# Re-timing the attention and FFN slot pipeline: deferred evacuations, split weight-piece transposes and a reordered start-up

A Trainium2 kernel in raw Bass, reviewed for correctness before it was run.

## The reference

~~~python
import numpy as np
import jax
import jax.numpy as jnp
def _softmax(x, axis=-1):
    return jax.nn.softmax(x, axis=axis)
def _gelu(x):
    return jax.nn.gelu(x, approximate=True)
def _silu(x):
    return jax.nn.silu(x)
def _sigmoid(x):
    return jax.nn.sigmoid(x)
def _layernorm(x, axis=-1, eps=1e-05):
    m = jnp.mean(x, axis=axis, keepdims=True)
    v = jnp.var(x, axis=axis, keepdims=True)
    return (x - m) / jnp.sqrt(v + eps)
def _scatter_add(tgt, idx, src, axis=0):
    return tgt.at[idx].add(src)
def _segment_sum(src, seg, n):
    return jax.ops.segment_sum(src, seg, n)
kernel_name = 'mk_xattn_ffn_d1_seqx_r2_732648'
def setup_inputs(seed: int=0):
    np.random.seed(seed)
    _w = jnp.asarray
    def _rec_inputs():
        import jax
        import jax.numpy as jnp
        _rk = jax.random.key(seed)
        x = -0.0002928 + 1 * jax.random.normal(jax.random.fold_in(_rk, 1), (8, 512, 512), jnp.float32)
        _lenS = 512 - jax.random.randint(jax.random.fold_in(_rk, 7), (8,), 0, max(1, 512 // 4) + 1, jnp.int32)
        _lenS2 = 120 - jax.random.randint(jax.random.fold_in(_rk, 8), (8,), 0, max(1, 120 // 4) + 1, jnp.int32)
        _ctx_1024P = jax.random.normal(jax.random.fold_in(_rk, 11), (8, 16, 512), jnp.float32)
        _ctx_1024c = jax.random.dirichlet(jax.random.fold_in(_rk, 511), 0.3 * jnp.ones((16,), jnp.float32), (8, 120))
        _ctx_1024t = jnp.einsum('bsk,bkd->bsd', _ctx_1024c, _ctx_1024P)
        _ctx_1024t = _ctx_1024t * jax.lax.rsqrt(jnp.mean(jnp.square(_ctx_1024t)) + 1e-12) * 0.953939
        ctx_1024 = -1.39393e-06 + 0.999914 * (_ctx_1024t + 0.3 * jax.random.normal(jax.random.fold_in(_rk, 611), (8, 120, 512), jnp.float32))
        _validS = jnp.arange(512)[None, :] < _lenS[:, None]
        _validS2 = jnp.arange(120)[None, :] < _lenS2[:, None]
        _causal = jnp.tril(jnp.ones((512, 512), dtype=bool))
        mask_Bx1xSxS2_ik1 = jnp.where(jnp.broadcast_to(_validS2[:, None, None, :], (8, 1, 512, 120)), 1, 0).astype(jnp.int32)
        return (x, ctx_1024, mask_Bx1xSxS2_ik1)
    x, ctx_1024, mask_Bx1xSxS2_ik1 = _rec_inputs()
    def _L0_xattn_setup():
        import jax, jax.numpy as jnp
        import numpy as np
        D_MODEL = 512
        H = 16
        D_K = D_MODEL // H
        B, S = (2, 1024)
        key = jax.random.key(seed)
        ks = jax.random.split(key, 13)
        scale = 1.0 / np.sqrt(D_MODEL)
        mk = lambda k: jax.random.normal(k, (D_MODEL, D_MODEL), dtype=jnp.float32) * scale
        return {'q': jax.random.normal(ks[0], (B, S, D_MODEL), dtype=jnp.float32), 'k': jax.random.normal(ks[1], (B, S, D_MODEL), dtype=jnp.float32), 'v': jax.random.normal(ks[2], (B, S, D_MODEL), dtype=jnp.float32), 'mask': jax.random.randint(ks[3], (B, 1, S, S), 0, 2, dtype=jnp.int32), 'wq': mk(ks[4]), 'bq': jnp.zeros((D_MODEL,), jnp.float32), 'wk': mk(ks[5]), 'bk': jnp.zeros((D_MODEL,), jnp.float32), 'wv': mk(ks[6]), 'bv': jnp.zeros((D_MODEL,), jnp.float32), 'wo': mk(ks[7]), 'bo': jnp.zeros((D_MODEL,), jnp.float32)}
    _L0_xattn_all = _L0_xattn_setup()
    _L0_xattn_in = {k: v for k, v in _L0_xattn_all.items() if k in ('wq', 'bq', 'wk', 'bk', 'wv', 'bv', 'wo', 'bo')}
    del _L0_xattn_all
    def _L0_ffn_setup():
        import jax, jax.numpy as jnp
        import numpy as np
        EPS = 1e-05
        def rmsnorm(x):
            return x * jax.lax.rsqrt(jnp.mean(x * x, axis=-1, keepdims=True) + EPS)
        def act_quant(x):
            scale = 127.0 / jnp.clip(jnp.max(jnp.abs(x), axis=-1, keepdims=True), 1e-05)
            q = jnp.clip(jnp.round(x * scale), -128.0, 127.0) / scale
            return x + jax.lax.stop_gradient(q - x)
        def weight_quant(w):
            scale = 1.0 / jnp.clip(jnp.mean(jnp.abs(w)), 1e-05)
            q = jnp.clip(jnp.round(w * scale), -1.0, 1.0) / scale
            return w + jax.lax.stop_gradient(q - w)
        def bitlinear(x, w, b):
            xq = act_quant(rmsnorm(x))
            wq = weight_quant(w)
            return jnp.einsum('bsd,fd->bsf', xq, wq) + b
        key = jax.random.key(seed)
        k0, k1, k2 = jax.random.split(key, 3)
        B, S, D, F = (2, 4096, 512, 2048)
        x = jax.random.normal(k0, (B, S, D), dtype=jnp.float32)
        w1 = jax.random.normal(k1, (F, D), dtype=jnp.float32) * (1.0 / np.sqrt(D))
        b1 = jnp.zeros((F,), dtype=jnp.float32)
        w2 = jax.random.normal(k2, (D, F), dtype=jnp.float32) * (1.0 / np.sqrt(F))
        b2 = jnp.zeros((D,), dtype=jnp.float32)
        return {'x': x, 'w1': w1, 'b1': b1, 'w2': w2, 'b2': b2}
    _L0_ffn_all = _L0_ffn_setup()
    _L0_ffn_in = {k: v for k, v in _L0_ffn_all.items() if k in ('w1', 'b1', 'w2', 'b2')}
    del _L0_ffn_all
    return {'x': x, 'ctx_1024': ctx_1024, 'mask_Bx1xSxS2_ik1': mask_Bx1xSxS2_ik1, 'L0_xattn_wq': _L0_xattn_in['wq'], 'L0_xattn_bq': _L0_xattn_in['bq'], 'L0_xattn_wk': _L0_xattn_in['wk'], 'L0_xattn_bk': _L0_xattn_in['bk'], 'L0_xattn_wv': _L0_xattn_in['wv'], 'L0_xattn_bv': _L0_xattn_in['bv'], 'L0_xattn_wo': _L0_xattn_in['wo'], 'L0_xattn_bo': _L0_xattn_in['bo'], 'L0_ffn_w1': _L0_ffn_in['w1'], 'L0_ffn_b1': _L0_ffn_in['b1'], 'L0_ffn_w2': _L0_ffn_in['w2'], 'L0_ffn_b2': _L0_ffn_in['b2']}
def reference(x, ctx_1024, mask_Bx1xSxS2_ik1, L0_xattn_wq, L0_xattn_bq, L0_xattn_wk, L0_xattn_bk, L0_xattn_wv, L0_xattn_bv, L0_xattn_wo, L0_xattn_bo, L0_ffn_w1, L0_ffn_b1, L0_ffn_w2, L0_ffn_b2):
    import jax
    import jax.numpy as jnp
    def _L0_xattn_ref(q, k, v, mask, wq, bq, wk, bk, wv, bv, wo, bo):
        import jax, jax.numpy as jnp
        import numpy as np
        D_MODEL = 512
        H = 16
        D_K = D_MODEL // H
        B, S = (2, 1024)
        b, s, _ = q.shape
        def proj(x, w, bias):
            y = x @ w + bias
            return y.reshape(b, -1, H, D_K).transpose(0, 2, 1, 3)
        Q = proj(q, wq, bq)
        K = proj(k, wk, bk)
        V = proj(v, wv, bv)
        scores = jnp.einsum('bhqd,bhkd->bhqk', Q, K) / jnp.sqrt(jnp.float32(D_K))
        scores = jnp.where(mask == 0, jnp.float32(1e-09), scores)
        attn = jax.nn.softmax(scores, axis=-1)
        x = jnp.einsum('bhqk,bhkd->bhqd', attn, V)
        x = x.transpose(0, 2, 1, 3).reshape(b, s, D_MODEL)
        return x @ wo + bo
    def _L0_ffn_ref(x, w1, b1, w2, b2):
        import jax, jax.numpy as jnp
        import numpy as np
        EPS = 1e-05
        def rmsnorm(x):
            return x * jax.lax.rsqrt(jnp.mean(x * x, axis=-1, keepdims=True) + EPS)
        def act_quant(x):
            scale = 127.0 / jnp.clip(jnp.max(jnp.abs(x), axis=-1, keepdims=True), 1e-05)
            q = jnp.clip(jnp.round(x * scale), -128.0, 127.0) / scale
            return x + jax.lax.stop_gradient(q - x)
        def weight_quant(w):
            scale = 1.0 / jnp.clip(jnp.mean(jnp.abs(w)), 1e-05)
            q = jnp.clip(jnp.round(w * scale), -1.0, 1.0) / scale
            return w + jax.lax.stop_gradient(q - w)
        def bitlinear(x, w, b):
            xq = act_quant(rmsnorm(x))
            wq = weight_quant(w)
            return jnp.einsum('bsd,fd->bsf', xq, wq) + b
        h = bitlinear(x, w1, b1)
        h = jax.nn.gelu(h, approximate=False)
        return bitlinear(h, w2, b2)
    x = x + _L0_xattn_ref(_layernorm(x, axis=-1), ctx_1024, ctx_1024, mask_Bx1xSxS2_ik1, L0_xattn_wq, L0_xattn_bq, L0_xattn_wk, L0_xattn_bk, L0_xattn_wv, L0_xattn_bv, L0_xattn_wo, L0_xattn_bo)
    x = x + _L0_ffn_ref(_layernorm(x, axis=-1), L0_ffn_w1, L0_ffn_b1, L0_ffn_w2, L0_ffn_b2)
    return x
_drawn_inputs = setup_inputs
def setup_inputs(seed=0):
    import zlib
    import numpy as np
    out = dict(_drawn_inputs(seed))
    spreads = {'L0_xattn_bq': (0.0, 0.324),
     'L0_xattn_bk': (0.0, 2.0),
     'L0_xattn_bv': (0.0, 0.1),
     'L0_xattn_bo': (0.0, 0.1),
     'L0_ffn_b1': (0.0, 0.1),
     'L0_ffn_b2': (0.0, 0.1)}
    factors = {}
    for name, (base, spread) in spreads.items():
        noise = np.random.default_rng([zlib.crc32(name.encode()), seed]).standard_normal(out[name].shape)
        drawn = base * np.exp(spread * noise) if base else spread * noise
        out[name] = jnp.asarray(drawn.astype(out[name].dtype))
    for name, factor in factors.items():
        out[name] = (out[name] * factor).astype(out[name].dtype)
    return out
~~~

## The kernel before

This version passed the check below.

Parts that the change does not touch are left out, as marked.

~~~python
from contextlib import ExitStack
import concourse.bass as bass
from concourse import mybir
ALU = mybir.AluOpType
ACT = mybir.ActivationFunctionType
F32 = mybir.dt.float32
F32R = mybir.dt.float32r
BF16 = mybir.dt.bfloat16
I32 = mybir.dt.int32
U8 = mybir.dt.uint8
AX_X = mybir.AxisListType.X
P = 128
LN_EPS = 1e-5
RMS_EPS = 1e-5
QUANT_FLOOR = 1e-5
QMAX = 127.0
MASKED_SCORE = 1e-9
H_FLOOR = QUANT_FLOOR * RMS_EPS ** 0.5
Y_FLOOR = QUANT_FLOOR * (RMS_EPS * LN_EPS) ** 0.5
MAGIC = 12582912.0
def xattn_bitffn_kernel(nc, x, ctx_in, mask, wq, bq, wk, bk, wv, bv, wo, bo, w1, b1, w2, b2, out):
    NB, S, D = x.shape
    S2 = ctx_in.shape[1]
    F = w1.shape[0]
    HD = 32
    HG = P // HD
    G = D // P
    T = S // P
    KD = D // P
    KF = F // P
    U = G * T
    CH = 512
    FC = F // CH
    GK = HG * S2
    SCALE = float(HD) ** -0.5
    assert S == CH and D == CH and GK <= CH and T == G and FC == 4 and KF == 16 and NB > 2
    NU = NB * U
    NT = NB * T
    LAG = 3
    LOAD0, BO0, ATT0, WO0, RES0, LN20, RX0 = 2, 5, 7, 8, 9, 10, 11
    UP0, B20, GELU0, SQ0, ABS0, QH0, DOWN0, HF0, YOUT0 = 12, 12, 16, 17, 17, 18, 20, 20, 24
    NSLOT = 4 * (NT - 1) + YOUT0 + 1
    XR = 6
    QR = 6
    def places(a):
        if a == 0:
            return {"c": 5, "v": 5, "k": 6, "kt": 7, "x": {4: (0, 1), 6: (2, 3)}, "mask": 8, "hide": 10, "ctx": 11}
        return {"c": 1, "k": 1, "kt": 3, "v": 5, "x": {2: (0, 1), 6: (2, 3)}, "mask": 4, "hide": 6, "ctx": 7}
    Q_AT = {9: 0, 10: 1, 13: 2, 14: 3}
    FIRST_Q = {0: 1, 1: 2, 2: 3}
    FIRST_V = 3
    STATS_AT = {7: 0, 8: 1, 11: 2, 12: 3}
    def tile_at(n, first):
        k, r = divmod(n - first, FC)
        return k if r == 0 and 0 <= k < NT else None
    PT = [("x", 0, k) for k in range(KD)] + [("c", 0, 0), ("k", 0, 0)]
    AJ = [("q", 0, 0), ("k", 0, 0)]
    for n in range(NSLOT):
        a, u = divmod(n, U)
        more = a + 1 < NB
        at = places(a)
        turned = at["x"].get(u, ()) if more else ()
        if LAG <= n < NU + LAG:
            PT.append(("p", n - LAG, 0))
        if turned:
            PT.append(("x", a + 1, turned[0]))
        if more and u == at["c"]:
            PT.append(("c", a + 1, 0))
        k = tile_at(n, ATT0)
        if k is not None:
            AJ.append(("o", k, 0))
        k = tile_at(n, WO0)
# ... lines 73 to 88 left out
    PT_N = {use: i for i, use in enumerate(PT)}
    AJ_N = {use: i for i, use in enumerate(AJ)}
    PT_ACT = {use: i for i, use in enumerate(use for use in PT if use[0] != "k")}
    AJ_ACT = {use: i for i, use in enumerate(use for use in AJ if use[0] in ("q", "k", "o"))}
    with ExitStack() as stack:
        def sb(name, shape, dt=F32):
            return stack.enter_context(nc.sbuf_tensor(name, shape, dt))
        def psum(name, shape, dt=F32):
            return stack.enter_context(nc.psum_tensor(name, shape, dt))
        def sem(name):
            return stack.enter_context(nc.semaphore(name))
# ... lines 100 to 188 left out
        TURN = (0, 1, 2, 3, 6, 5, 7, 4)
        ROUND_AT = (2, 2, 3, 3, 8, 8, 9, 9)
        TURN_AT = (3, 4, 5, 6, 9, 10, 11, 12)
        SUM_ACT_AT = {0: 2, 2: 4, 5: 6}
        SUM_DVE_AT = {0: 3, 4: 5, 6: 7}
        TOTAL_AT = {1: 0, 7: 1}
        SCALES_AT = {2: 0, 8: 1}
# ... lines 196 to 202 left out
        def _(sp):
# ... lines 204 to 210 left out
            def load_residual(k):
                b, t = divmod(k, T)
                if k == 2:
                    sp.wait_ge(s["wT_full"], 4 * (TURN.index(5) + 1))
                wait(sp, f"out{x2_at(k)}", 16 * (k // XR))
                sp.dma_start(x2[:, x2_at(k)], xt_v[b, t]).then_inc(s[f"res{x2_at(k)}_in"], 16)
            def turn_x(k):
                wait(sp, "qx_ready", k + 1)
                wait(sp, "z_full", FC * (k - 2))
                sp.dma_start_transpose(q_xT[:, k % 3], q_x[:, k % 2]).then_inc(s[f"qxT{k % 3}_in"], 16)
            def turn_h(k):
# ... lines 222 to 228 left out
            def slot(n):
# ... lines 230 to 249 left out
                k = tile_at(n, QH0)
                if k is not None:
                    turn_h(k)
                if a + 1 < NB and u == at["mask"]:
                    wait(sp, "pt_full", PT_N[("k", a + 1, 0)] + 1)
                    sp.dma_start(mask_in, mask_v[a + 1]).then_inc(s["mask_in"], 16)
                if a + 2 < NB and u == 7:
                    wait(sp, "pt_full", PT_N[("x", a + 1, 3)] + 1)
                    sp.dma_start(xn[:], x_v[a + 2]).then_inc(s["x_in"], 16)
                if a + 2 < NB and u == at["ctx"]:
                    wait(sp, "hidden_ready", a + 2)
                    sp.dma_start(ctx_s, ctx_in[a + 2]).then_inc(s["ctx_in"], 16)
            sp.dma_start(xn[:], x_v[0]).then_inc(s["x_in"], 16)
            sp.dma_start(ctx_s, ctx_in[0]).then_inc(s["ctx_in"], 16)
            sp.dma_start(stage.rearrange("p (k n) -> p k n", k=KD), wq.rearrange("(k p) n -> p k n", p=P)
                         ).then_inc(s["wq_in"], 16)
            sp.dma_start(wk_s[:], wk.rearrange("(k p) n -> p k n", p=P)).then_inc(s["wk_in"], 16)
            sp.dma_start(mask0_in, mask_v[0]).then_inc(s["mask_in"], 16)
            for p in range(3):
                load_piece(p)
            sp.dma_start(wv_s[:], wv.rearrange("(k p) n -> p k n", p=P)).then_inc(s["wv_in"], 16)
            load_piece(3)
            wait(sp, "pt_full", PT_N[("x", 0, 3)] + 1)
            sp.dma_start(xn[:], x_v[1]).then_inc(s["x_in"], 16)
            sp.wait_ge(s["wq_split"], 1)
            sp.dma_start(stage.rearrange("p (k n) -> p k n", k=KD), wo.rearrange("(k p) n -> p k n", p=P)
                         ).then_inc(s["wo_in"], 16)
            sp.dma_start(bv_row[:], bv.rearrange("(a d) -> a d", a=1).to_broadcast([S2, D])).then_inc(s["bv_in"], 16)
            wait(sp, "pt_full", PT_N[("k", 0, 0)] + 1)
            sp.dma_start(ctx_s, ctx_in[1]).then_inc(s["ctx_in"], 16)
            load_piece(4)
            for v, dst in ((bo, bo_row), (b1, b1_row), (b2, b2_row)):
                sp.dma_start(dst[:], v.rearrange("(a d) -> a d", a=1).to_broadcast([P, v.shape[0]])
                             ).then_inc(s["bias_in"], 16)
            for n in range(NSLOT):
                slot(n)
            for i in range(XR):
                wait(sp, f"out{i}", 16 * len(range((i - 4) % XR, NT, XR)))
        @block.tensor
        def _(pe):
            def pt_bank(use):
                i = PT_N[use]
                if i >= 2:
                    kind, a, k = PT[i - 2]
                    if kind == "x":
                        wait(pe, "xT_low", KD * a + k + 1)
                    elif kind == "k":
                        wait(pe, "keyT_ready", a + 1)
                    else:
                        wait(pe, "pt_evac", PT_ACT[PT[i - 2]] + 1)
                return ps_t[i % 2]
            def a_bank(use):
                i = AJ_N[use]
                if i >= 1:
# ... lines 304 to 310 left out
                    else:
                        wait(pe, "a_evac", AJ_ACT[AJ[i - 1]] + 1)
                return ps_a
            def product3(bank, k, kinds):
                for i, (w, m) in enumerate(kinds):
                    last = nc.tensor.matmul(bank, w, m, start=(k == 0 and i == 0), stop=(k == KD - 1 and i == 2))
                return last
            def turn_xn(a, k):
                bank = pt_bank(("x", a, k))
                wait(pe, "xn_ready", T * (a + 1))
                for t in range(T):
                    last = nc.tensor.transpose(bank[:, t * P:(t + 1) * P], xn[:, t, k * P:(k + 1) * P], ident[:])
                last.then_inc(s["pt_full"], 1)
            def turn_ctx(a):
                bank = pt_bank(("c", a, 0))
                wait(pe, "ctx_in", 16 * (a + 1))
                for k in range(KD):
                    last = nc.tensor.transpose(bank[:, k * S2:(k + 1) * S2], ctx_s[:, k * P:(k + 1) * P],
                                               ident[0:S2, 0:S2])
                last.then_inc(s["pt_full"], 1)
            def turn_keys(a):
                bank = pt_bank(("k", a, 0))
                wait(pe, "a_evac", AJ_ACT[("k", a, 0)] + 1)
                for g in range(G):
                    last = nc.tensor.transpose(bank[:, g * S2:(g + 1) * S2], ctx_s[:, g * P:(g + 1) * P],
                                               ident[0:S2, 0:S2])
                last.then_inc(s["pt_full"], 1)
            def project_ctx(a, what, w):
                bank = a_bank((what, a, 0))
# ... lines 340 to 342 left out
                last.then_inc(s["a_full"], 1)
            def project_q(a, g):
                bank = a_bank(("q", a, g))
                if g == 0:
                    wait(pe, "xT_low", KD * (a + 1))
                for k in range(KD):
                    wh, wl = wq_h[:, k, g * P:(g + 1) * P], wq_l[:, k, g * P:(g + 1) * P]
# ... lines 350 to 359 left out
            def turn_probs(n):
                bank = pt_bank(("p", n, 0))
                wait(pe, "prob_ready", n + 1)
                for i in range(HG):
                    last = nc.tensor.transpose(bank[0:S2, i * P:(i + 1) * P], prob[:, n % 3, i * S2:(i + 1) * S2],
                                               ident[:])
                last.then_inc(s["pt_full"], 1)
            def attend(k):
                a = k // T
# ... lines 369 to 386 left out
            def ffn_up(k, c):
# ... lines 388 to 393 left out
                else:
                    wait(pe, "z_evac", j - 2)
                    if j <= Z0 + 2:
                        pe.wait_ge(s["exp_done"], NU)
                if c == 0:
                    wait(pe, f"qxT{k % 3}_in", 16 * (k // 3 + 1))
# ... lines 400 to 410 left out
                for f in range(4 * q, 4 * q + 4):
                    last = nc.tensor.matmul(ps_y[:], q_hT[:, k % 2, f], w2T[:, f], start=(f == 0), stop=(f == KF - 1))
                if q == 3:
                    last.then_inc(s["y_full"], 1)
            def total_weights(m):
                pe.wait_ge(s["abs_act"], 2 * (m + 1))
                pe.wait_ge(s["abs_dve"], 2 * (m + 1))
                wait(pe, "wT_act", 8 * m)
                nc.tensor.matmul(ps_z[:, 0:4], ones, w_abs[:, m], start=True, stop=True).then_inc(s["w_sum"], 1)
            def turn_piece(j):
                p = TURN[j]
                if j % 2 == 0:
                    pe.wait_ge(s["w_ready_dve"], j // 2 + 1)
                else:
                    pe.wait_ge(s["w_ready_pool"], j // 2 + 1)
                for q in range(4):
                    if q % 2 == 0:
                        wait(pe, "wT_act", 2 * j + q // 2)
                        bank = ps_z
                    else:
                        wait(pe, "wT_dve", 2 * j + q // 2)
                        bank = ps_y
                    for c in range(4):
                        col = c * D + q * P if p < 4 else (4 * q + c) * P
                        last = nc.tensor.transpose(bank[:, c * P:(c + 1) * P], piece_buf[p][:, col:col + P], ident[:])
                    last.then_inc(s["wT_full"], 1)
            def slot(n):
                a, u = divmod(n, U)
                more = a + 1 < NB
                at = places(a)
                turned = at["x"].get(u, ()) if more else ()
                if n < NU:
                    scores(n)
                if LAG <= n < NU + LAG:
                    turn_probs(n - LAG)
                if turned:
                    turn_xn(a + 1, turned[0])
                if more and u == at["c"]:
                    turn_ctx(a + 1)
                if n in TOTAL_AT:
                    total_weights(TOTAL_AT[n])
                if n in TURN_AT:
                    turn_piece(TURN_AT.index(n))
                if 0 <= n - UP0 < FC * NT:
                    ffn_up((n - UP0) // FC, (n - UP0) % FC)
                k = tile_at(n, ATT0)
                if k is not None:
                    attend(k)
                if 0 <= n - DOWN0 < FC * NT:
                    ffn_down((n - DOWN0) // FC, (n - DOWN0) % FC)
                k = tile_at(n, WO0)
                if k is not None:
                    project_out(k)
                if n in FIRST_Q:
                    project_q(0, FIRST_Q[n])
                if n == FIRST_V:
                    pe.wait_ge(s["wv_in"], 16)
                    project_ctx(0, "v", wv_s)
                if more and u == at["k"]:
                    project_ctx(a + 1, "k", wk_s)
                if more and u == at["v"]:
                    project_ctx(a + 1, "v", wv_s)
                if more and u in Q_AT:
                    project_q(a + 1, Q_AT[u])
                if more and u == at["kt"]:
                    turn_keys(a + 1)
                if turned:
                    turn_xn(a + 1, turned[1])
            pe.wait_ge(s["consts_pool"], 2)
            for k in range(KD):
                turn_xn(0, k)
            turn_ctx(0)
            pe.wait_ge(s["wq_split"], 1)
            project_q(0, 0)
            pe.wait_ge(s["wk_in"], 16)
            project_ctx(0, "k", wk_s)
            turn_keys(0)
            for n in range(NSLOT):
                slot(n)
        @block.scalar
        def _(act):
            def evac_xn(a, k):
                wait(act, "pt_full", PT_N[("x", a, k)] + 1)
                nc.scalar.copy(xnT_h[:, k], ps_t[PT_N[("x", a, k)] % 2][:]).then_inc(s["pt_evac"], 1)
            def evac_ctx(a):
                wait(act, "pt_full", PT_N[("c", a, 0)] + 1)
                nc.scalar.copy(ctxT[:], ps_t[PT_N[("c", a, 0)] % 2][:, 0:KD * S2].rearrange("p (k c) -> p k c", k=KD)
                               ).then_inc(s["pt_evac"], 1)
            def evac_probs(n):
                k, g = divmod(n, G)
                if g == 0 and k > 0:
                    wait(act, "a_full", AJ_N[("o", k - 1, 0)] + 1)
                wait(act, "pt_full", PT_N[("p", n, 0)] + 1)
                nc.scalar.copy(probT[0:S2, g], ps_t[PT_N[("p", n, 0)] % 2][0:S2, :].rearrange("p (h q) -> p h q", h=HG)
                               ).then_inc(s["pt_evac"], 1)
            def evac_q(a, g):
                wait(act, "a_full", AJ_N[("q", a, g)] + 1)
                first = T * a % QR
                whole = min(T, QR - first)
# ... lines 510 to 516 left out
                last.then_inc(s["a_evac"], 1)
            def evac_o(k):
                wait(act, "a_full", AJ_N[("o", k, 0)] + 1)
                nc.scalar.copy(oT_h[:, k % 2], ps_a[:].rearrange("p (g q) -> p g q", g=G)).then_inc(s["a_evac"], 1)
            def evac_keys(a):
                wait(act, "a_full", AJ_N[("k", a, 0)] + 1)
                nc.scalar.copy(ctx_s, ps_a[0:S2, :]).then_inc(s["a_evac"], 1)
            def exps(n):
                wait(act, "sc_max", n + 1)
                if n >= LAG:
                    wait(act, "pt_full", PT_N[("p", n - LAG, 0)] + 1)
                for i in range(HG):
                    last = nc.scalar.activation(prob[:, n % 3, i * S2:(i + 1) * S2],
                                                ps_s[n % 3][:, i * S2:(i + 1) * S2], ACT.Exp,
                                                bias=nmax[:, n % 4, i:i + 1], accum_out=psums[:, n % 4, i:i + 1])
                last.then_inc(s["exp_done"], 1)
            def gelu(k):
                wait(act, "z_evac", FC * (k + 1))
                nc.scalar.activation(hid[:, k % 2], hid[:, k % 2], ACT.Gelu).then_inc(s["gelu_done"], 1)
            def square_h(k):
                wait(act, "gelu_done", k + 1)
                if k > 0:
                    wait(act, f"qhT{(k - 1) % 2}_in", 16 * ((k - 1) // 2 + 1))
                nc.scalar.activation(q_h[:], hid[:, k % 2], ACT.Square, accum_out=hs[:, 0, k % T:k % T + 1]
                                     ).then_inc(s["sq_done"], 1)
            def sum_abs(p):
                act.wait_ge(s[f"piece{p}_in"], 16)
                if p:
                    act.wait_ge(s["abs_act"], p // 2)
                m, j = divmod(p, 4)
                nc.scalar.activation(q_h[:], piece_buf[p], ACT.Abs, accum_out=w_abs[:, m, j:j + 1]
                                     ).then_inc(s["abs_act"], 1)
            def evac_piece(j, q):
                m, r = divmod(TURN[j], 4)
                act.wait_ge(s["wT_full"], 4 * j + q + 1)
                if m == 0:
                    dst, src = w1T[:, q, r * CH:(r + 1) * CH], ps_z[:]
                else:
                    dst = w2T[:, 4 * q:4 * q + 4, r * P:(r + 1) * P]
                    src = ps_z[:].rearrange("p (c d) -> p c d", c=4)
                nc.scalar.activation(dst, src, ACT.Copy, bias=-MAGIC).then_inc(s["wT_act"], 1)
            def slot(n):
                a, u = divmod(n, U)
                more = a + 1 < NB
                at = places(a)
                attended = tile_at(n, ATT0)
                if attended is None and LAG <= n < NU + LAG:
                    evac_probs(n - LAG)
                if more and u == at["c"]:
                    evac_ctx(a + 1)
                if n < NU:
                    exps(n)
                if n in TURN_AT:
                    evac_piece(TURN_AT.index(n), 0)
                    evac_piece(TURN_AT.index(n), 2)
                if attended is not None:
                    evac_o(attended)
                    if n < NU + LAG:
                        evac_probs(n - LAG)
                if n == 1:
                    act.wait_ge(s["wo_in"], 16)
                    nc.scalar.copy(wo_h[:], stage.rearrange("p (k n) -> p k n", k=KD)).then_inc(s["wo_high"], 1)
                k = tile_at(n, SQ0)
                if k is not None:
                    square_h(k)
                if n in FIRST_Q:
                    evac_q(0, FIRST_Q[n])
                if more and u == at["k"]:
                    evac_keys(a + 1)
                if more and u in Q_AT:
                    evac_q(a + 1, Q_AT[u])
                if more and u in at["x"]:
                    evac_xn(a + 1, at["x"][u][0])
                    evac_xn(a + 1, at["x"][u][1])
                if n in SUM_ACT_AT:
                    sum_abs(SUM_ACT_AT[n])
                k = tile_at(n, GELU0)
                if k is not None:
                    gelu(k)
            for v, dst in ((bq, bq_col), (bk, bk_col)):
                act.dma_start(dst[:], v.rearrange("(g p) -> p g", p=P), allow_slow_non_contiguous=True
                              ).then_inc(s["bias_col_in"], 16)
            act.wait_ge(s["wq_in"], 16)
            nc.scalar.copy(wq_h[:], stage.rearrange("p (k n) -> p k n", k=KD)).then_inc(s["wq_high"], 1)
            for k in range(KD):
                evac_xn(0, k)
            evac_ctx(0)
            act.wait_ge(s["bias_ready"], 1)
            evac_q(0, 0)
            evac_keys(0)
            sum_abs(0)
            for n in range(NSLOT):
                slot(n)
        @block.vector
        def _(dve):
            v = nc.vector
            def xT_low(a, k):
                wait(dve, "pt_evac", PT_ACT[("x", a, k)] + 1)
                v.tensor_tensor(xnT_l[:, k], ps_t[PT_N[("x", a, k)] % 2][:], xnT_h[:, k].bitcast(F32), ALU.subtract
                                ).then_inc(s["xT_low"], 1)
            def oT_low(k):
                wait(dve, "a_evac", AJ_ACT[("o", k, 0)] + 1)
                v.tensor_tensor(oT_l[:, k % 2], ps_a[:].rearrange("p (g q) -> p g q", g=G),
                                oT_h[:, k % 2].bitcast(F32), ALU.subtract).then_inc(s["oT_low"], 1)
            def add_bv(a):
                if a == 0:
                    dve.wait_ge(s["bv_in"], 16)
                wait(dve, "a_full", AJ_N[("v", a, 0)] + 1)
                v.tensor_tensor(v_s[:, a % 2], ps_a[0:S2, :], bv_row[:], ALU.add).then_inc(s["v_ready"], 1)
            def add_bk(a):
                wait(dve, "pt_full", PT_N[("k", a, 0)] + 1)
                wait(dve, "k_ready", G * a)
                v.tensor_tensor(keyT[:], ps_t[PT_N[("k", a, 0)] % 2][:, 0:G * S2].rearrange("p (g c) -> p g c", g=G),
                                bk_col[:].unsqueeze(2).to_broadcast([P, G, S2]), ALU.add
                                ).then_inc(s["keyT_ready"], 1)
            def ln1_stats(a, t):
                wait(dve, "x_in", 16 * (a + 1))
                v.bn_stats(out=bn1[:, t], in_=xn[:, t]).then_inc(s["ln1_part"], 1)
                wait(dve, "ln1_part", T * a + t + 1)
                v.bn_aggr(out=mv1[:, t], in_=bn1[:, t]).then_inc(s["ln1_stats"], 1)
            def hide(a, src):
                wait(dve, "mask_in", 16 * (a + 1))
                v.tensor_scalar(hidden_key[:, a % 2], src, 0.0, None, ALU.is_equal).then_inc(s["hidden_ready"], 1)
            def softmax_max(n):
                k, g = divmod(n, G)
# ... lines 642 to 648 left out
                v.tensor_reduce(out=nmax[:, n % 4], in_=sc, op=ALU.max, axis=AX_X, negate=True
                                ).then_inc(s["sc_max"], 1)
            def invert_sums(n):
                wait(dve, "exp_done", n + 1)
                v.reciprocal(pinv[:, n % 4], psums[:, n % 4]).then_inc(s["inv_ready"], 1)
            def residual(k):
                wait(dve, "xres_ready", k + 1)
                wait(dve, "a_full", AJ_N[("w", k, 0)] + 1)
                v.tensor_tensor(x2[:, x2_at(k)], ps_a[:], x2[:, x2_at(k)], ALU.add).then_inc(s["x2_ready"], 1)
            def ln2_scales(k):
                t = k % T
# ... lines 660 to 674 left out
                v.reciprocal(yq[:, 2, t:t + 1], yq[:, 1, t:t + 1]).then_inc(s["y_scales"], 1)
            def evac_up(k, c):
                if c == 0:
                    wait(dve, "qh_ready", k - 1)
                    wait(dve, "ydeq_ready", k + 1)
                wait(dve, "z_full", FC * k + c + 1)
                v.scalar_tensor_tensor(hid[:, k % 2, c * CH:(c + 1) * CH], z_bank(FC * k + c)[:],
                                       y_deq[:, k % 8:k % 8 + 1], b1_row[:, c * CH:(c + 1) * CH], ALU.mult, ALU.add
# ... lines 683 to 693 left out
            def evac_down(k):
# ... lines 695 to 697 left out
                v.scalar_tensor_tensor(x2[:, x2_at(k)], ps_y[:], h_deq[:, k % T:k % T + 1], x2[:, x2_at(k)], ALU.mult,
                                       ALU.add).then_inc(s["y_evac"], 1)
            def weight_scales(m):
                dve.wait_ge(s["w_sum"], m + 1)
# ... lines 702 to 716 left out
            def round_piece(j):
# ... lines 718 to 723 left out
                v.tensor_scalar(piece, piece, MAGIC + 1.0, MAGIC - 1.0, ALU.min, ALU.max
                                ).then_inc(s["w_ready_dve"], 1)
            def evac_piece(j, q):
                m, r = divmod(TURN[j], 4)
                dve.wait_ge(s["wT_full"], 4 * j + q + 1)
                if m == 0:
                    dst, src = w1T[:, q, r * CH:(r + 1) * CH], ps_y[:]
                else:
                    dst = w2T[:, 4 * q:4 * q + 4, r * P:(r + 1) * P]
                    src = ps_y[:].rearrange("p (c d) -> p c d", c=4)
                v.tensor_scalar(dst, src, -MAGIC, None, ALU.add).then_inc(s["wT_dve"], 1)
            def slot(n):
                a, u = divmod(n, U)
                more = a + 1 < NB
                at = places(a)
                k = tile_at(n, YOUT0)
                if k is not None:
                    evac_down(k)
                k = tile_at(n, RES0)
                if k is not None:
                    residual(k)
                if n < NU:
                    softmax_max(n)
                if 0 < n <= NU:
                    invert_sums(n - 1)
                if n in SCALES_AT:
                    weight_scales(SCALES_AT[n])
                if n in TURN_AT:
                    evac_piece(TURN_AT.index(n), 1)
                    evac_piece(TURN_AT.index(n), 3)
                if 0 <= n - UP0 < FC * NT:
                    evac_up((n - UP0) // FC, (n - UP0) % FC)
                k = tile_at(n, ATT0)
                if k is not None:
                    oT_low(k)
                if n == FIRST_V:
                    add_bv(0)
                if more and u == at["v"]:
                    add_bv(a + 1)
                if more and u == at["kt"]:
                    add_bk(a + 1)
                if more and u in at["x"]:
                    xT_low(a + 1, at["x"][u][0])
                    xT_low(a + 1, at["x"][u][1])
                for j in range(0, 8, 2):
                    if n == ROUND_AT[j]:
                        round_piece(j)
                if n == 1:
                    dve.wait_ge(s["wo_high"], 1)
                    v.tensor_tensor(wo_l[:], stage.rearrange("p (k n) -> p k n", k=KD), wo_h[:].bitcast(F32),
                                    ALU.subtract).then_inc(s["wo_split"], 1)
                if n in SUM_DVE_AT:
                    sum_abs(SUM_DVE_AT[n])
                k = tile_at(n, ABS0)
                if k is not None:
                    h_scale(k)
                k = tile_at(n, LN20)
# ... lines 781 to 788 left out
                    ln1_stats(a + 2, STATS_AT[u])
            v.memset(masked_c[:], MASKED_SCORE).then_inc(s["consts_dve"], 1)
            for t in range(T):
                ln1_stats(0, t)
            dve.wait_ge(s["consts_pool"], 2)
            v.tensor_reduce(out=own_head[:], in_=ident[:].rearrange("p (h d) -> p h d", h=HG), op=ALU.add, axis=AX_X
                            ).then_inc(s["consts_dve"], 1)
            dve.wait_ge(s["bias_col_in"], 32)
            v.tensor_scalar(bq_col[:], bq_col[:], SCALE, None, ALU.mult).then_inc(s["bias_ready"], 1)
            dve.wait_ge(s["wq_high"], 1)
            v.tensor_tensor(wq_l[:], stage.rearrange("p (k n) -> p k n", k=KD), wq_h[:].bitcast(F32), ALU.subtract
                            ).then_inc(s["wq_split"], 1)
            for k in range(KD):
                xT_low(0, k)
            hide(0, mask0_in)
            add_bk(0)
            sum_abs(1)
            for n in range(NSLOT):
                if n == UP0:
                    dve.wait_ge(s["bias_in"], 48)
                slot(n)
        @block.gpsimd
        def _(pool):
            gp = nc.gpsimd
            def ln1_factors(a):
                wait(pool, "ln1_stats", T * (a + 1))
                gp.tensor_scalar(ln1[:, 0], mv1[:, :, 1], LN_EPS, 1.0, ALU.add, ALU.mult).then_inc(s["ln1_math"], 1)
                wait(pool, "ln1_math", 3 * a + 1)
                gp.tensor_tensor(ln1[:, 1], ln1[:, 0], neg_half[:], ALU.pow).then_inc(s["ln1_math"], 1)
                gp.tensor_scalar(ln1[:, 2], mv1[:, :, 0], -1.0, 0.0, ALU.mult, ALU.add).then_inc(s["ln1_math"], 1)
                wait(pool, "ln1_math", 3 * a + 3)
            def ln1_apply(tiles):
                for t in tiles:
                    gp.tensor_scalar(xn[:, t], xn[:, t], ln1[:, 2, t:t + 1], ln1[:, 1, t:t + 1], ALU.add, ALU.mult
                                     ).then_inc(s["xn_ready"], 1)
            def spread_keys(a, g):
                wait(pool, "keyT_ready", a + 1)
# ... lines 826 to 830 left out
            def add_bo(k):
                wait(pool, f"res{x2_at(k)}_in", 16 * (k // XR + 1))
                gp.tensor_tensor(x2[:, x2_at(k)], x2[:, x2_at(k)], bo_row[:], ALU.add).then_inc(s["xres_ready"], 1)
            def round_x(k):
                t = k % T
# ... lines 836 to 843 left out
            def y_factor(k):
# ... lines 845 to 855 left out
                gp.tensor_scalar(y_deq[:, k % 8:k % 8 + 1], yq[:, 5, t:t + 1], QUANT_FLOOR, w_deq[:, 0:1], ALU.max,
                                 ALU.mult).then_inc(s["ydeq_ready"], 1)
            def add_b2(k):
                wait(pool, "y_sub", k + 1)
                gp.tensor_tensor(x2[:, x2_at(k)], x2[:, x2_at(k)], b2_row[:], ALU.add).then_inc(s["x2b2_ready"], 1)
            def normalize(n):
                wait(pool, "inv_ready", n + 1)
                pr = prob[:, n % 3].rearrange("p (h c) -> p h c", h=HG)
                gp.tensor_tensor(pr, pr, pinv[:, n % 4].unsqueeze(2).to_broadcast([P, HG, S2]), ALU.mult
                                 ).then_inc(s["prob_ready"], 1)
            def round_h(k):
# ... lines 867 to 871 left out
                wait(pool, "h_magic", k + 1)
                gp.tensor_scalar(q_h[:], hid[:, k % 2], 1.0, -MAGIC, ALU.mult, ALU.add).then_inc(s["qh_ready"], 1)
            def h_factor(k):
                t = k % T
# ... lines 876 to 886 left out
            def round_piece(j):
                m = TURN[j] // 4
                piece = piece_buf[TURN[j]]
                pool.wait_ge(s["w_stats"], 4 * m + 4)
                pool.wait_ge(s[f"piece{TURN[j]}_in"], 16)
                gp.tensor_scalar(piece, piece, w_inv[:, m:m + 1], MAGIC, ALU.mult, ALU.add
                                 ).then_inc(s["w_round_pool"], 1)
                pool.wait_ge(s["w_round_pool"], j // 2 + 1)
                gp.tensor_scalar(piece, piece, MAGIC + 1.0, MAGIC - 1.0, ALU.min, ALU.max
                                 ).then_inc(s["w_ready_pool"], 1)
            def slot(n):
                a, u = divmod(n, U)
                k = tile_at(n, QH0)
                if k is not None:
                    round_h(k)
                k = tile_at(n, RX0)
                if k is not None:
                    round_x(k)
                if 0 < n <= NU:
                    normalize(n - 1)
                if k is not None:
                    y_factor(k)
                if a + 1 < NB and u in (13, 14, 15):
                    spread_keys(a + 1, u - 13)
                if 0 < a < NB and u == 0:
                    spread_keys(a, 3)
                k = tile_at(n, HF0)
                if k is not None:
                    h_factor(k)
                for j in range(1, 8, 2):
                    if n == ROUND_AT[j]:
                        round_piece(j)
                k = tile_at(n, B20)
                if k is not None:
                    add_b2(k)
# ... lines 922 to 929 left out
                if a + 2 < NB and u == 13:
                    ln1_factors(a + 2)
                    ln1_apply((0, 1))
                if 0 < a and a + 1 < NB and u == 0:
                    ln1_apply((2, 3))
            gp.memset(ident[:], 0.0).then_inc(s["consts_pool"], 1)
            pool.wait_ge(s["consts_pool"], 1)
            gp.affine_select(out=ident[:], in_=ident[:], compare_op=ALU.not_equal, fill=1.0, base=0,
                             pattern=[[-1, P]], channel_multiplier=1).then_inc(s["consts_pool"], 1)
            gp.memset(neg_half[:], -0.5).then_inc(s["consts_pool"], 1)
            gp.memset(ones, 1.0).then_inc(s["consts_pool"], 1)
            pool.wait_ge(s["consts_pool"], 4)
            ln1_factors(0)
            ln1_apply(range(T))
            pool.wait_ge(s["consts_dve"], 2)
            for g in range(G):
                spread_keys(0, g)
            for n in range(NSLOT):
                slot(n)
_INS = ['x', 'ctx_1024', 'mask_Bx1xSxS2_ik1', 'L0_xattn_wq', 'L0_xattn_bq', 'L0_xattn_wk', 'L0_xattn_bk',
        'L0_xattn_wv', 'L0_xattn_bv', 'L0_xattn_wo', 'L0_xattn_bo', 'L0_ffn_w1', 'L0_ffn_b1', 'L0_ffn_w2', 'L0_ffn_b2']
_OUTS = [((8, 512, 512), 'float32')]
def kernel(**inputs):
# ... lines 953 to 958 left out
    for name in _INS:
        a = _np.ascontiguousarray(inputs[name])
        arrays[f"in_{name}_dram"] = a
        args.append(nc.dram_tensor(f"in_{name}_dram", a.shape, _mybir.dt.from_np(a.dtype), kind="ExternalInput").ap())
    for i, (shape, dtype) in enumerate(_OUTS):
        dt = _mybir.dt.from_np(_np.dtype(dtype))
        args.append(nc.dram_tensor(f"out_{i}_dram", shape, dt, kind="ExternalOutput").ap())
# ... lines 966 to 969 left out
~~~

## The change

The change shortens the start-up and removes stalls inside each slot of the software pipeline. Context and keys are turned first, while x is still being normalised by Pool and the Vector engine together, and two query groups are projected before slot 0. Evacuations of work that PE issues late in a slot move to the start of the next slot on ScalarE and VectorE. The exponentials, the inverse sums and the normalisation shift one slot later, weight pieces are transposed in two halves, and the FFN up-projection starts one slot later.

~~~diff
--- before.py
+++ after.py
@@ -37,25 +37,25 @@
     NU = NB * U
     NT = NB * T
     LAG = 3
     LOAD0, BO0, ATT0, WO0, RES0, LN20, RX0 = 2, 5, 7, 8, 9, 10, 11
-    UP0, B20, GELU0, SQ0, ABS0, QH0, DOWN0, HF0, YOUT0 = 12, 12, 16, 17, 17, 18, 20, 20, 24
+    UP0, B20, GELU0, SQ0, ABS0, QH0, DOWN0, HF0, YOUT0 = 13, 12, 16, 17, 17, 18, 20, 20, 24
     NSLOT = 4 * (NT - 1) + YOUT0 + 1
     XR = 6
     QR = 6
     def places(a):
         if a == 0:
-            return {"c": 5, "v": 5, "k": 6, "kt": 7, "x": {4: (0, 1), 6: (2, 3)}, "mask": 8, "hide": 10, "ctx": 11}
-        return {"c": 1, "k": 1, "kt": 3, "v": 5, "x": {2: (0, 1), 6: (2, 3)}, "mask": 4, "hide": 6, "ctx": 7}
+            return {"c": 4, "v": 5, "k": 6, "kt": 7, "x": {4: (0, 1), 6: (2, 3)}, "mask": 8, "hide": 10, "ctx": 11}
+        return {"c": 0, "k": 1, "kt": 3, "v": 5, "x": {2: (0, 1), 6: (2, 3)}, "mask": 4, "hide": 6, "ctx": 7}
     Q_AT = {9: 0, 10: 1, 13: 2, 14: 3}
-    FIRST_Q = {0: 1, 1: 2, 2: 3}
-    FIRST_V = 3
+    FIRST_Q = {0: 2, 1: 3}
+    FIRST_V = 2
     STATS_AT = {7: 0, 8: 1, 11: 2, 12: 3}
     def tile_at(n, first):
         k, r = divmod(n - first, FC)
         return k if r == 0 and 0 <= k < NT else None
-    PT = [("x", 0, k) for k in range(KD)] + [("c", 0, 0), ("k", 0, 0)]
-    AJ = [("q", 0, 0), ("k", 0, 0)]
+    PT = [("c", 0, 0), ("k", 0, 0)] + [("x", 0, k) for k in range(KD)]
+    AJ = [("k", 0, 0), ("q", 0, 0), ("q", 0, 1)]
     for n in range(NSLOT):
         a, u = divmod(n, U)
         more = a + 1 < NB
         at = places(a)
@@ -260,24 +260,24 @@
                     wait(sp, "hidden_ready", a + 2)
                     sp.dma_start(ctx_s, ctx_in[a + 2]).then_inc(s["ctx_in"], 16)
             sp.dma_start(xn[:], x_v[0]).then_inc(s["x_in"], 16)
             sp.dma_start(ctx_s, ctx_in[0]).then_inc(s["ctx_in"], 16)
+            sp.dma_start(wk_s[:], wk.rearrange("(k p) n -> p k n", p=P)).then_inc(s["wk_in"], 16)
             sp.dma_start(stage.rearrange("p (k n) -> p k n", k=KD), wq.rearrange("(k p) n -> p k n", p=P)
                          ).then_inc(s["wq_in"], 16)
-            sp.dma_start(wk_s[:], wk.rearrange("(k p) n -> p k n", p=P)).then_inc(s["wk_in"], 16)
             sp.dma_start(mask0_in, mask_v[0]).then_inc(s["mask_in"], 16)
             for p in range(3):
                 load_piece(p)
             sp.dma_start(wv_s[:], wv.rearrange("(k p) n -> p k n", p=P)).then_inc(s["wv_in"], 16)
             load_piece(3)
+            wait(sp, "pt_full", PT_N[("k", 0, 0)] + 1)
+            sp.dma_start(ctx_s, ctx_in[1]).then_inc(s["ctx_in"], 16)
             wait(sp, "pt_full", PT_N[("x", 0, 3)] + 1)
             sp.dma_start(xn[:], x_v[1]).then_inc(s["x_in"], 16)
             sp.wait_ge(s["wq_split"], 1)
             sp.dma_start(stage.rearrange("p (k n) -> p k n", k=KD), wo.rearrange("(k p) n -> p k n", p=P)
                          ).then_inc(s["wo_in"], 16)
             sp.dma_start(bv_row[:], bv.rearrange("(a d) -> a d", a=1).to_broadcast([S2, D])).then_inc(s["bv_in"], 16)
-            wait(sp, "pt_full", PT_N[("k", 0, 0)] + 1)
-            sp.dma_start(ctx_s, ctx_in[1]).then_inc(s["ctx_in"], 16)
             load_piece(4)
             for v, dst in ((bo, bo_row), (b1, b1_row), (b2, b2_row)):
                 sp.dma_start(dst[:], v.rearrange("(a d) -> a d", a=1).to_broadcast([P, v.shape[0]])
                              ).then_inc(s["bias_in"], 16)
@@ -416,15 +416,15 @@
                 pe.wait_ge(s["abs_act"], 2 * (m + 1))
                 pe.wait_ge(s["abs_dve"], 2 * (m + 1))
                 wait(pe, "wT_act", 8 * m)
                 nc.tensor.matmul(ps_z[:, 0:4], ones, w_abs[:, m], start=True, stop=True).then_inc(s["w_sum"], 1)
-            def turn_piece(j):
+            def turn_piece(j, quarters):
                 p = TURN[j]
                 if j % 2 == 0:
                     pe.wait_ge(s["w_ready_dve"], j // 2 + 1)
                 else:
                     pe.wait_ge(s["w_ready_pool"], j // 2 + 1)
-                for q in range(4):
+                for q in quarters:
                     if q % 2 == 0:
                         wait(pe, "wT_act", 2 * j + q // 2)
                         bank = ps_z
                     else:
@@ -449,9 +449,9 @@
                     turn_ctx(a + 1)
                 if n in TOTAL_AT:
                     total_weights(TOTAL_AT[n])
                 if n in TURN_AT:
-                    turn_piece(TURN_AT.index(n))
+                    turn_piece(TURN_AT.index(n), (0, 1))
                 if 0 <= n - UP0 < FC * NT:
                     ffn_up((n - UP0) // FC, (n - UP0) % FC)
                 k = tile_at(n, ATT0)
                 if k is not None:
@@ -471,21 +471,24 @@
                 if more and u == at["v"]:
                     project_ctx(a + 1, "v", wv_s)
                 if more and u in Q_AT:
                     project_q(a + 1, Q_AT[u])
+                if n in TURN_AT:
+                    turn_piece(TURN_AT.index(n), (2, 3))
                 if more and u == at["kt"]:
                     turn_keys(a + 1)
                 if turned:
                     turn_xn(a + 1, turned[1])
             pe.wait_ge(s["consts_pool"], 2)
-            for k in range(KD):
-                turn_xn(0, k)
             turn_ctx(0)
-            pe.wait_ge(s["wq_split"], 1)
-            project_q(0, 0)
             pe.wait_ge(s["wk_in"], 16)
             project_ctx(0, "k", wk_s)
             turn_keys(0)
+            for k in range(KD):
+                turn_xn(0, k)
+            pe.wait_ge(s["wq_split"], 1)
+            project_q(0, 0)
+            project_q(0, 1)
             for n in range(NSLOT):
                 slot(n)
         @block.scalar
         def _(act):
@@ -522,10 +525,10 @@
                 wait(act, "a_full", AJ_N[("k", a, 0)] + 1)
                 nc.scalar.copy(ctx_s, ps_a[0:S2, :]).then_inc(s["a_evac"], 1)
             def exps(n):
                 wait(act, "sc_max", n + 1)
-                if n >= LAG:
-                    wait(act, "pt_full", PT_N[("p", n - LAG, 0)] + 1)
+                if n >= 3:
+                    wait(act, "pt_full", PT_N[("p", n - 3, 0)] + 1)
                 for i in range(HG):
                     last = nc.scalar.activation(prob[:, n % 3, i * S2:(i + 1) * S2],
                                                 ps_s[n % 3][:, i * S2:(i + 1) * S2], ACT.Exp,
                                                 bias=nmax[:, n % 4, i:i + 1], accum_out=psums[:, n % 4, i:i + 1])
@@ -558,53 +561,54 @@
             def slot(n):
                 a, u = divmod(n, U)
                 more = a + 1 < NB
                 at = places(a)
+                if n - 1 in TURN_AT:
+                    evac_piece(TURN_AT.index(n - 1), 2)
+                if n - 1 in FIRST_Q:
+                    evac_q(0, FIRST_Q[n - 1])
+                if more and u - 1 == at["k"]:
+                    evac_keys(a + 1)
+                if more and u - 1 in Q_AT:
+                    evac_q(a + 1, Q_AT[u - 1])
+                if more and u - 1 in at["x"]:
+                    evac_xn(a + 1, at["x"][u - 1][1])
+                if 0 < n <= NU:
+                    exps(n - 1)
                 attended = tile_at(n, ATT0)
-                if attended is None and LAG <= n < NU + LAG:
+                if attended is not None:
+                    evac_o(attended)
+                if LAG <= n < NU + LAG:
                     evac_probs(n - LAG)
                 if more and u == at["c"]:
                     evac_ctx(a + 1)
-                if n < NU:
-                    exps(n)
+                if more and u in at["x"]:
+                    evac_xn(a + 1, at["x"][u][0])
                 if n in TURN_AT:
                     evac_piece(TURN_AT.index(n), 0)
-                    evac_piece(TURN_AT.index(n), 2)
-                if attended is not None:
-                    evac_o(attended)
-                    if n < NU + LAG:
-                        evac_probs(n - LAG)
                 if n == 1:
                     act.wait_ge(s["wo_in"], 16)
                     nc.scalar.copy(wo_h[:], stage.rearrange("p (k n) -> p k n", k=KD)).then_inc(s["wo_high"], 1)
                 k = tile_at(n, SQ0)
                 if k is not None:
                     square_h(k)
-                if n in FIRST_Q:
-                    evac_q(0, FIRST_Q[n])
-                if more and u == at["k"]:
-                    evac_keys(a + 1)
-                if more and u in Q_AT:
-                    evac_q(a + 1, Q_AT[u])
-                if more and u in at["x"]:
-                    evac_xn(a + 1, at["x"][u][0])
-                    evac_xn(a + 1, at["x"][u][1])
                 if n in SUM_ACT_AT:
                     sum_abs(SUM_ACT_AT[n])
                 k = tile_at(n, GELU0)
                 if k is not None:
                     gelu(k)
             for v, dst in ((bq, bq_col), (bk, bk_col)):
                 act.dma_start(dst[:], v.rearrange("(g p) -> p g", p=P), allow_slow_non_contiguous=True
                               ).then_inc(s["bias_col_in"], 16)
+            evac_ctx(0)
+            evac_keys(0)
             act.wait_ge(s["wq_in"], 16)
             nc.scalar.copy(wq_h[:], stage.rearrange("p (k n) -> p k n", k=KD)).then_inc(s["wq_high"], 1)
             for k in range(KD):
                 evac_xn(0, k)
-            evac_ctx(0)
             act.wait_ge(s["bias_ready"], 1)
             evac_q(0, 0)
-            evac_keys(0)
+            evac_q(0, 1)
             sum_abs(0)
             for n in range(NSLOT):
                 slot(n)
         @block.vector
@@ -741,31 +745,33 @@
                     evac_down(k)
                 k = tile_at(n, RES0)
                 if k is not None:
                     residual(k)
+                if n - 1 in TURN_AT:
+                    evac_piece(TURN_AT.index(n - 1), 3)
+                if n - 1 == FIRST_V:
+                    add_bv(0)
+                if more and u - 1 == at["v"]:
+                    add_bv(a + 1)
+                if more and u - 1 == at["kt"]:
+                    add_bk(a + 1)
+                if 1 < n <= NU + 1:
+                    invert_sums(n - 2)
                 if n < NU:
                     softmax_max(n)
-                if 0 < n <= NU:
-                    invert_sums(n - 1)
+                if more and u - 1 in at["x"]:
+                    xT_low(a + 1, at["x"][u - 1][1])
                 if n in SCALES_AT:
                     weight_scales(SCALES_AT[n])
+                if 0 <= n - UP0 < FC * NT:
+                    evac_up((n - UP0) // FC, (n - UP0) % FC)
                 if n in TURN_AT:
                     evac_piece(TURN_AT.index(n), 1)
-                    evac_piece(TURN_AT.index(n), 3)
-                if 0 <= n - UP0 < FC * NT:
-                    evac_up((n - UP0) // FC, (n - UP0) % FC)
                 k = tile_at(n, ATT0)
                 if k is not None:
                     oT_low(k)
-                if n == FIRST_V:
-                    add_bv(0)
-                if more and u == at["v"]:
-                    add_bv(a + 1)
-                if more and u == at["kt"]:
-                    add_bk(a + 1)
                 if more and u in at["x"]:
                     xT_low(a + 1, at["x"][u][0])
-                    xT_low(a + 1, at["x"][u][1])
                 for j in range(0, 8, 2):
                     if n == ROUND_AT[j]:
                         round_piece(j)
                 if n == 1:
@@ -794,15 +800,19 @@
             v.tensor_reduce(out=own_head[:], in_=ident[:].rearrange("p (h d) -> p h d", h=HG), op=ALU.add, axis=AX_X
                             ).then_inc(s["consts_dve"], 1)
             dve.wait_ge(s["bias_col_in"], 32)
             v.tensor_scalar(bq_col[:], bq_col[:], SCALE, None, ALU.mult).then_inc(s["bias_ready"], 1)
+            add_bk(0)
+            for t in (2, 3):
+                dve.wait_ge(s["ln1_math"], 3)
+                v.tensor_scalar(xn[:, t], xn[:, t], ln1[:, 2, t:t + 1], ln1[:, 1, t:t + 1], ALU.add, ALU.mult
+                                ).then_inc(s["xn_ready"], 1)
             dve.wait_ge(s["wq_high"], 1)
             v.tensor_tensor(wq_l[:], stage.rearrange("p (k n) -> p k n", k=KD), wq_h[:].bitcast(F32), ALU.subtract
                             ).then_inc(s["wq_split"], 1)
             for k in range(KD):
                 xT_low(0, k)
             hide(0, mask0_in)
-            add_bk(0)
             sum_abs(1)
             for n in range(NSLOT):
                 if n == UP0:
                     dve.wait_ge(s["bias_in"], 48)
@@ -895,17 +905,16 @@
                 gp.tensor_scalar(piece, piece, MAGIC + 1.0, MAGIC - 1.0, ALU.min, ALU.max
                                  ).then_inc(s["w_ready_pool"], 1)
             def slot(n):
                 a, u = divmod(n, U)
+                if 1 < n <= NU + 1:
+                    normalize(n - 2)
                 k = tile_at(n, QH0)
                 if k is not None:
                     round_h(k)
                 k = tile_at(n, RX0)
                 if k is not None:
                     round_x(k)
-                if 0 < n <= NU:
-                    normalize(n - 1)
-                if k is not None:
                     y_factor(k)
                 if a + 1 < NB and u in (13, 14, 15):
                     spread_keys(a + 1, u - 13)
                 if 0 < a < NB and u == 0:
@@ -939,9 +948,9 @@
             gp.memset(neg_half[:], -0.5).then_inc(s["consts_pool"], 1)
             gp.memset(ones, 1.0).then_inc(s["consts_pool"], 1)
             pool.wait_ge(s["consts_pool"], 4)
             ln1_factors(0)
-            ln1_apply(range(T))
+            ln1_apply(range(2))
             pool.wait_ge(s["consts_dve"], 2)
             for g in range(G):
                 spread_keys(0, g)
             for n in range(NSLOT):
~~~

## The check

The check is the build for the chip, then a run in the instruction-level simulator with its race detector on. The run must end, and the outputs must be finite and agree with the reference within bounds. The ways it can end:

A. it passes
B. a data race: two accesses to the same memory (SBUF, PSUM or DRAM) that nothing orders, a PSUM bank conflict among them
C. a semaphore race: a wait that different increments can meet, or an increment or clear that is not ordered with a wait and can change what the wait sees
D. deadlock or hang: instructions wait on each other for ever, whether the build finds the cycle, the simulator stops, or the run times out
E. NaN or inf turns up in an output or on the way
F. wrong values: finite, but they differ from the reference by more than the check allows
G. a read of memory that was never written or still holds another tile's data, or an access out of bounds
H. the build refuses the kernel: no space, an operand or instruction that the hardware rules do not allow, or a check of the builder such as low-precision accumulation
I. the chip stops the program with an error

## The review, before the run

`pt_evac` and `a_evac` are bare counters. A consumer waits for `PT_ACT[use] + 1` or `AJ_ACT[use] + 1`. That is right only if ScalarE evacuates in exactly the order of PT and AJ, so order is the main risk here.

**AJ order.** There is one use per slot: q02 at 0, q03 at 1, v0 at 2, v1 at 5, k1 at 6, o0 at 7, w0 at 8. The preamble is k, q0, q1 on both PE and ScalarE. Deferred `evac_q` and `evac_keys` run before the next slot's `evac_o`. Safe.

**PT order, preamble.** PE turns c, k, x0..x3. ScalarE runs `evac_ctx(0)`, then `evac_xn(0, k)`. The order matches. `x(0,1)` reuses the key bank after `keyT_ready` 1, and `add_bk(0)` now comes before the Vector engine's tiles 2 and 3, so there is no cycle.

**PT order, slots.** PE and PT use p, `x` turned[0], c, keys, `x` turned[1]. ScalarE now runs the previous slot's turned[1], then p, **c, x turned[0]**. The last two are swapped, which matters only when c and x share a slot.
- For a >= 1, c is at 0 and x at 2 and 6, so they never meet.
- For a = 0, the new `places` gives `"c": 4` with `"x": {4: (0, 1), ...}`. They meet at n = 4. Before the change c was at 5.

**Slot 4 in numbers.** PT_ACT is c0=0, x00..x03=1..4, p0=5, p1=6, x10=7, c1=8, x11=9.
- ScalarE runs `evac_probs(1)` (count 7), `evac_ctx(1)` (count 8), `evac_xn(1, 0)` (count 9).
- VectorE's `xT_low(1, 0)` waits for `PT_ACT[("x", 1, 0)] + 1` = 8, which the context copy satisfies.
- It then reads `xnT_h[:, 0]` while ScalarE is still to write it, and reads the same `ps_t` bank that ScalarE is reading.

Does anything else order the two? Before `xT_low(1, 0)`, VectorE waits in `evac_piece(1, 1)` for `wT_full` 6. PE reaches that after `wT_act` 2, which comes from `evac_piece(0, 2)` at the start of ScalarE's slot 4, ahead of `evac_xn(1, 0)`. `w_ready_pool` and `wT_dve` do not pass through that copy either. No edge exists.

The Trainium skill's "PSUM — Partial Sum Buffer" counts two engines reading one bank and quadrant at once as a collision. `turn_xn(1, 1)` also waits for `xT_low` 5. If VectorE runs early, `xnT_l` is computed against batch 0's high part.

The opposite mix-up is harmless: waits for c1 need 9, which the later x copy supplies.

**Other places checked.**
- `xn_ready` now has Pool and VectorE as incrementers. PE needs all 4, and batch 1's increments follow the reload of `xn`, which waits for `pt_full` of x03. Safe.
- `dve.wait_ge(s["ln1_math"], 3)` covers both factors. Safe.
- `prob[n % 3]`: `exps(n)` waits for `pt_full` of p(n-3). Safe.
- `nmax` and `psums` (4 deep): `invert_sums(n-2)` precedes `softmax_max(n)`. `pinv` is ordered through `exp_done` and the probability transposes. Safe.
- Split `turn_piece`: quarters 2 and 3 wait for `wT_act` and `wT_dve` 2j+1, raised in the same slot with no dependence on later PE work. No deadlock.
- `total_weights(1)` at slot 7 needs `wT_act` 8, reached at the start of ScalarE's slot 7. Safe.
- `UP0` = 13: `evac_up(k, 3)` falls in slot 16+4k, where `gelu(k)` ends ScalarE's slot. No cycle.
- `ctx_s` and `mask_in` keep the order context, keys, mask, context. Safe.
- `exps` ends at slot NU, and `invert_sums` and `normalize` at NU+1. All units are covered.
- Shapes, dtypes and numerics do not change.

**Least trust:** ScalarE's `evac_ctx` before `evac_xn` at n = 4.

Chances: A 5%, B 84%, C 3%, D 3%, E 1%, F 3%, G 1%, H 0%, I 0%.

Forecast: B

## The result

The version failed with a data race.

~~~text
PsumBankConflict: PSUM bank conflict (core 0): DVE READ(ps_t0) and the earlier Activation READ(ps_t0) both use PSUM bank 3, partitions 0-31, and nothing orders them: the earlier instruction is Activation instruction #39 and engine DVE is only synchronized with Activation instructions through #38. Two engines may not access one 2048-byte PSUM bank within the same 32-partition quadrant at the same time, reads included and whether or not their bytes overlap (here partitions 0-127 on Activation and 0-127 on DVE): the bank is one single-ported RAM per partition and the hardware does not arbitrate. On trn2 the NEFF runs to completion and NRT reports TRAINIUM_NC_ERROR_TYPE_PSUM_COLLISION (NRT_EXEC_COMPLETED_WITH_ERR, code 1004), a colliding read can return corrupted data and a colliding Activation or DVE write is mostly dropped; measured for every pairing of a PE write, an Activation read or write and a DVE read or write in one block, clean across quadrants and across banks. Order the two with a semaphore wait, or put them on different banks. (neuron-cc's scheduler fences such pairs, in a pass concourse does not run; Tile serializes the accesses to each PSUM bank.)
Prior Instruction I-4951 : ACT TensorCopy wait:S[pt_full]>=9 out=[dt.float32r@xnT_h_set:[[2048, 128], [1, 512]]] in=[dt.float32@ps_t0_set:[[512, 128], [1, 512]]]  update:S[pt_evac]++1
Current Instruction I-6497 : DVE TensorTensor wait:S[pt_evac]>=8 out=[dt.float32r@xnT_l_set:[[2048, 128], [1, 512]]] in=[dt.float32@ps_t0_set:[[512, 128], [1, 512]], dt.float32@xnT_h_set:[[2048, 128], [1, 512]]] op=AluOpType.subtract  update:S[xT_low]++1
~~~

## The repair

A later version passed the same check. Against the failing version:

~~~diff
--- before.py
+++ after.py
@@ -573,22 +573,22 @@
                 if more and u - 1 in at["x"]:
                     evac_xn(a + 1, at["x"][u - 1][1])
                 if 0 < n <= NU:
                     exps(n - 1)
                 attended = tile_at(n, ATT0)
                 if attended is not None:
                     evac_o(attended)
                 if LAG <= n < NU + LAG:
                     evac_probs(n - LAG)
+                if more and u in at["x"]:
+                    evac_xn(a + 1, at["x"][u][0])
                 if more and u == at["c"]:
                     evac_ctx(a + 1)
-                if more and u in at["x"]:
-                    evac_xn(a + 1, at["x"][u][0])
                 if n in TURN_AT:
                     evac_piece(TURN_AT.index(n), 0)
                 if n == 1:
                     act.wait_ge(s["wo_in"], 16)
                     nc.scalar.copy(wo_h[:], stage.rearrange("p (k n) -> p k n", k=KD)).then_inc(s["wo_high"], 1)
                 k = tile_at(n, SQ0)
                 if k is not None:
                     square_h(k)
                 if n in SUM_ACT_AT:
~~~

## Why

ScalarE's evacuations of the `ps_t` banks all raise one counter, `pt_evac`. A consumer finds its own copy by position: `xT_low` waits for `PT_ACT[("x", a, k)] + 1`. That works only if ScalarE copies in the order in which `PT` lists the uses.

The change moved batch 1's context turn from slot 5 to slot 4 (`"c": 4` in `places(0)`), where `"x": {4: (0, 1), ...}` already places an x turn. In one slot, `PT` appends `turned[0]` before the context, and PE turns them in that order. The rewritten ScalarE slot does the opposite: `evac_ctx(a + 1)` stands above `evac_xn(a + 1, at["x"][u][0])`.

The positions in `PT` are c0=0, k0=1, x of batch 0 = 2 to 5, p0=6, p1=7, x(1,0)=8, c1=9. The key turn is left out of `PT_ACT`, which gives x(1,0)=7 and c1=8.

In slot 4, ScalarE raises `pt_evac` to 7 with `evac_probs(1)`, to 8 with the context copy and to 9 with the copy for x(1,0). VectorE's `xT_low(1, 0)` waits for 8, so the context copy releases it.

The message shows these numbers. The Activation copy carries `wait:S[pt_full]>=9`, which is position 8 plus one, so it is x(1,0); position 8 is even, so the bank is `ps_t0`. The DVE subtract carries `wait:S[pt_evac]>=8`. The tool has DVE synchronised with Activation through #38, while the x copy is #39. Nothing stands between the two evacuations in the slot, so #38 fits the context copy.

The same pair has a second unordered dependence. The subtract reads `xnT_h` (its second input), and the Activation copy writes it. The tool stopped at the bank conflict and did not report this one. If VectorE came first, it would subtract batch 0's high part. No run shows such a value.

The repair swaps the two statements, so that ScalarE runs p1, x(1,0), c1 as `PT` and PE do. `pt_evac` 8 is then raised by the x copy and 9 by the context copy, and each wait means its own producer. This is a cure: it restores the dependence for the bank and for `xnT_h` together. PE's turn of x(1,1) is covered too, because it waits for `xT_low`, which now follows the copy.

For later batches the swap does nothing, since c is in slot 0 and x in slots 2 and 6. The repair touches no other line, so the reordered start-up, the split `turn_piece`, the delayed exponentials and `UP0 = 13` stand unchanged in the version that passed.

The version before also had `evac_ctx` above `evac_xn` in the slot. It was harmless there, because c was in slot 5 and x in slots 4 and 6. Putting `"c": 5` back should therefore also restore the order (not run).

The evidence does not settle whether the two reads overlapped in simulated time, or whether outputs would have been wrong. The tool reports missing order.

## On a chip

It can do harm on a chip if the two engines meet: the Trainium skill's "PSUM — Partial Sum Buffer" measures ScalarE and VectorE reads of one bank and quadrant as a collision that ends with status 1004 and mostly returns wrong data. By the code, a VectorE that runs ahead would also read the old `xnT_h`. Nothing shown tells whether the timing on a chip would bring them together.

## The review in hindsight

The review was right in letter, cause and place. What decided it was comparing ScalarE's order of evacuation with `PT` slot by slot, and then asking in which slot the swapped pair could meet: "Before the change c was at 5." Counting `PT_ACT` out gave the wait of 8 that the tool later printed.

It then looked for any other edge that might order the two, through `evac_piece(1, 1)`, `wT_full` 6 and `wT_act` 2, and found that the edge ends ahead of `evac_xn(1, 0)`. Without that step the forecast would have been a guess, because an unrelated wait can close such a gap. It also saw that the opposite mix-up, c1 waiting for 9, does no harm.

No real flaw shows in the part that mattered.

## What to carry to other kernels

Where one semaphore counts several kinds of work and waits are computed from a list, the incrementing engine must issue that work in exactly the list's order. When a schedule table is edited, look for slots in which two kinds now meet that never met before: an order of statements that was harmless can become wrong there. Count the increments of that slot and check that the awaited value is not reached before the producer's own increment. For PSUM, ask this of reads against reads too, since two engines reading one bank and quadrant need an order.
